# A change to a kernel

A Trainium2 kernel in raw Bass for eight cores. Each change is traced through the code before it is run; then its result is given, and at the end why.

## The inputs

From the reference program:

~~~python
kernel_name = 'mk_prb_d1_jaxref_4096_8fb84b'
def setup_inputs(seed: int = 0):
    np.random.seed(seed)
    _w = jnp.asarray
    def _L0_attn_setup():
        import jax, jax.numpy as jnp
        import numpy as np
        EMB = 4096
        HEADS = 32
        SCALE = 4
        D = EMB // HEADS
        HKV = HEADS // SCALE
        B, S = (2, 2048)
        key = jax.random.key(seed)
        ks = jax.random.split(key, 7)
        std = 0.02
        return {'x': jax.random.normal(ks[0], (B, S, EMB), jnp.float32), 'Wq': jax.random.normal(ks[1], (EMB, D, HEADS), jnp.float32) * std, 'bq': jnp.zeros((D, HEADS), jnp.float32), 'Wk': jax.random.normal(ks[2], (EMB, D, HKV), jnp.float32) * std, 'bk': jnp.zeros((D, HKV), jnp.float32), 'Wv': jax.random.normal(ks[3], (EMB, D, HKV), jnp.float32) * std, 'bv': jnp.zeros((D, HKV), jnp.float32)}
    _L0_attn_in = _L0_attn_setup()
    def _L0_ffn_setup():
        import jax, jax.numpy as jnp
        import numpy as np
        SCALING = 32.0 / 16.0
        def _dequantize(qweight, scales, zeros):
            high = (qweight >> 4).astype(jnp.float32)
            low = (qweight & 15).astype(jnp.float32)
            O, half = qweight.shape
            w = jnp.stack([high, low], axis=-1).reshape(O, half * 2)
            return w * scales.astype(jnp.float32)[:, None] + zeros.astype(jnp.float32)[:, None]
        key = jax.random.key(seed)
        ks = jax.random.split(key, 6)
        B, S, IN, OUT, R = (4, 2048, 4096, 4096, 16)
        x = jax.random.normal(ks[0], (B, S, IN), dtype=jnp.float32)
        qweight = jax.random.randint(ks[1], (OUT, IN // 2), 0, 256, dtype=jnp.int32)
        scales = (jax.random.uniform(ks[2], (OUT,), dtype=jnp.float32) * 0.01 + 0.0001).astype(jnp.float16)
        zeros = (jax.random.normal(ks[3], (OUT,), dtype=jnp.float32) * 0.05).astype(jnp.float16)
        lora_A = jax.random.normal(ks[4], (R, IN), dtype=jnp.float32) * (1.0 / np.sqrt(IN))
        lora_B = jax.random.normal(ks[5], (OUT, R), dtype=jnp.float32) * 0.01
        return {'x': x, 'qweight': qweight, 'scales': scales, 'zeros': zeros, 'lora_A': lora_A, 'lora_B': lora_B}
    _L0_ffn_in = _L0_ffn_setup()
    _d = {
        "L0_attn_x": _L0_attn_in["x"],
        "L0_attn_Wq": _L0_attn_in["Wq"],
        "L0_attn_bq": _L0_attn_in["bq"],
        "L0_attn_Wk": _L0_attn_in["Wk"],
        "L0_attn_bk": _L0_attn_in["bk"],
        "L0_attn_Wv": _L0_attn_in["Wv"],
        "L0_attn_bv": _L0_attn_in["bv"],
        "L0_ffn_qweight": _L0_ffn_in["qweight"],
        "L0_ffn_scales": _L0_ffn_in["scales"],
        "L0_ffn_zeros": _L0_ffn_in["zeros"],
        "L0_ffn_lora_A": _L0_ffn_in["lora_A"],
        "L0_ffn_lora_B": _L0_ffn_in["lora_B"],
    }
    _x0 = _d["L0_attn_x"]
    _d["L0_attn_x"] = jax.random.normal(jax.random.fold_in(jax.random.key(seed), 1), (1, 16384, 4096), dtype=_x0.dtype)
    del _x0
    return _d
~~~

## The kernel

This version passes the check below. Parts that the changes do not touch are left out, as marked.

~~~python
import numpy as np
import ml_dtypes
from contextlib import ExitStack
import concourse.bass as bass
import concourse.mybir as mybir
import concourse.bass_utils as _bu
from concourse.bass_utils import run_bass_kernel_spmd
if not getattr(_bu, "_ldw_patched", False):
    _orig_run_command = _bu.run_command
    def _run_command_ldw(cmd, *a, **kw):
        try:
            cmd = ["--enable-ldw-opt=true" if c == "--enable-ldw-opt=false" else c
                   for c in cmd]
        except TypeError:
            pass
        return _orig_run_command(cmd, *a, **kw)
    _bu.run_command = _run_command_ldw
    _bu._ldw_patched = True
F32 = mybir.dt.float32
BF16 = mybir.dt.bfloat16
F16 = mybir.dt.float16
FP8 = mybir.dt.float8e4
I32 = mybir.dt.int32
U8 = mybir.dt.uint8
AF = mybir.ActivationFunctionType
ALU = mybir.AluOpType
AX = mybir.AxisListType
BF = ml_dtypes.bfloat16
NCORES = 8
TOKC = 2048
MT = TOKC // 128
KT = 32
FNB = 8
NU = FNB * MT
NG = TOKC // 16
NH = 2 * NG
INVSQ = 0.08838834764831845
EPS = 1e-5
XS = 512.0
DENSE = (NU - MT) * KT
S0 = 40
HP = 13
AT_MT = 6
AT_LONG = AT_MT + 1
LEAD = 96
TAIL = 160
def hit(s, off, period, n):
    q, r = divmod(s - off, period)
    return q if r == 0 and 0 <= q < n else None
def phased(s, phase, period=HP):
    return s + (S0 + phase - s) % period
def unit_end(u):
    return 32 * (u - MT + 1) + (28 if u % MT == MT - 2 else 0)
def x_slot(u):
    return low_slot(u - 3) + 22 if u >= MT + 3 else -90 + 32 * (u - MT)
def scale_slot(u):
    s = unit_end(u) + 1
    return s if (s - S0) % HP in range(1, AT_MT + 1) else phased(s, 2)
def low_slot(u):
    if u < MT:
        return -1000
    if u % MT == MT - 2:
        ready = scale_slot(u) + 5
        return phased(ready, 0) if ready < S0 + HP * (NH - 1) else unit_end(u) + 18
    ready = scale_slot(u) + 5
    k = -(-(ready - S0) // (2 * HP)) * 2
    return S0 + HP * max(k, 2) if k <= NH else unit_end(u) + 18
def long_slot(p):
    return S0 + HP * p + AT_LONG
NPER = DENSE // HP + 12
STEPS = {}
_scaled = {(scale_slot(u) - S0) // HP for u in range(MT, NU)
           if (scale_slot(u) - S0) % HP > 2}
def _place(step, first, last):
    free = [p for p in range(first, last) if p not in STEPS]
    calm = [p for p in free[:2] if p not in _scaled]
    p = (calm or free)[0]
    STEPS[p] = [step]
    return p
# ... lines 80 to 94 left out
STEP_AT = {long_slot(p): v for p, v in STEPS.items()}
OUT_AT = {v[1:]: s for s, l in STEP_AT.items() for v in l if v[0] == "out"}
RECIP_OF = {s: v[1] for s, l in STEP_AT.items() for v in l if v[0] == "recip"}
OUT_OF = {s: m for (m, i), s in OUT_AT.items() if i == 3}
SPLIT_AT = {v[1]: s for s, l in sorted(STEP_AT.items()) for v in l if v[0] == "split"}
def og_slot(m):
    return OUT_AT[m, 3]
def direct(u):
    return low_slot(u) + 7 > og_slot(u % MT) + 35
RAW_AT = {SPLIT_AT[n - 2] + 10: n for n in range(18, 64)}
SCALE_AT = {}
for _u in range(MT, NU):
    SCALE_AT.setdefault(scale_slot(_u), []).append(_u)
LOW_AT = {}
for _u in range(MT, NU):
    LOW_AT.setdefault(low_slot(_u), []).append(_u)
X_AT = {}
for _u in range(MT + 1, NU):
    X_AT.setdefault(x_slot(_u), []).append(_u)
DIRECT = [u for u in range(NU) if direct(u) and u % MT < MT - 1]
FIXUP = [u for m in range(MT - 1) for u in range(m, NU, MT) if not direct(u)]
LAST = [u for u in range(MT - 1, NU, MT) if not direct(u)]
LAST_AT = {OUT_AT[MT - 1, i // 2] + 3 + 5 * (i % 2): u for i, u in enumerate(LAST)}
FIX_LOAD = {}
FIX_ADD = {}
# ... lines 120 to 137 left out
ADDS = []
for _u in range(NU):
    ADDS.append((ADDS[-1] if ADDS else 0) + (2 if direct(_u) else 1))
def build_program():
    nc = bass.Bass("TRN2", target_bir_lowering=False)
    xin = nc.dram_tensor("xin", [TOKC, 4096], F32, kind="ExternalInput").ap()
    wq = nc.dram_tensor("wq", [8192, 2048], F32, kind="ExternalInput").ap()
    wk = nc.dram_tensor("wk", [256, 16384], F32, kind="ExternalInput").ap()
    wv = nc.dram_tensor("wv", [256, 16384], F32, kind="ExternalInput").ap()
    qt = nc.dram_tensor("qt", [8192, 1024], I32, kind="ExternalInput").ap()
    aaug = nc.dram_tensor("aaug", [128, 544], F32, kind="ExternalInput").ap()
    lorabt = nc.dram_tensor("lorabt", [16, 4096], F32, kind="ExternalInput").ap()
    bqin = nc.dram_tensor("bqin", [1, 4096], F32, kind="ExternalInput").ap()
    bkin = nc.dram_tensor("bkin", [1, 1024], F32, kind="ExternalInput").ap()
    bvin = nc.dram_tensor("bvin", [128, 8], F32, kind="ExternalInput").ap()
    scin = nc.dram_tensor("scin", [1, 4096], F16, kind="ExternalInput").ap()
    zrin = nc.dram_tensor("zrin", [1, 4096], F16, kind="ExternalInput").ap()
    identin = nc.dram_tensor("identin", [128, 128], BF16, kind="ExternalInput").ap()
    maskin = nc.dram_tensor("maskin", [128, 4], BF16, kind="ExternalInput").ap()
    selin = nc.dram_tensor("selin", [128, 512], BF16, kind="ExternalInput").ap()
    lscin = nc.dram_tensor("lscin", [17, 1], F32, kind="ExternalInput").ap()
    out_h = nc.dram_tensor("out", [TOKC, 4096], F32, kind="ExternalOutput").ap()
    wqs_d = nc.dram_tensor("wqs_d", [256, 16384], BF16, kind="Internal").ap()
    qd = nc.dram_tensor("qd", [TOKC, 1024], BF16, kind="Internal").ap()
    kd = nc.dram_tensor("kd", [TOKC, 1024], BF16, kind="Internal").ap()
    vd = nc.dram_tensor("vd", [4096, 512], BF16, kind="Internal").ap()
    bd = nc.dram_tensor("bd", [1, 2048], BF16, kind="Internal").ap()
    od = nc.dram_tensor("od", [TOKC, 1152], F32, kind="Internal").ap()
    ogd = nc.dram_tensor("ogd", [TOKC, 1024], BF16, kind="Internal").ap()
    with ExitStack() as ctx:
        psum = lambda *a: ctx.enter_context(nc.psum_tensor(*a))
        XB = 16512
        TB = XB + 131072
        def sb(name, shape, dtype, off):
            return nc.alloc_sbuf_tensor_at(name, shape, dtype, offset=off).ap()
        xnT = sb("xnT", [128, KT, TOKC], BF16, XB)
        ffw0 = sb("ffw0", [128, 2, 4, 2048], U8, TB)
        rawl = [sb(f"rawl{i}", [128, 1024], U8, TB + off) for i, off in
                enumerate([17472 + 1024 * i for i in range(6)] + [28672, 29696])]
        bqs = sb("bqs", [128, 4, 8], F32, TB + 80640)
        bks = sb("bks", [128, 8], F32, TB + 80768)
        bsum = sb("bsum", [128, 2, 8], BF16, TB + 80800)
        abf = sb("abf", [128, KT, 17], BF16, TB + 16384)
        tl = sb("tl", [128, 2, 512], F32, TB + 18432)
        xrl = sb("xrl", [128, 4, 512], F32, TB + 24576)
        xt0 = sb("xt0", [128, 4096], F32, TB + 32768)
        xt1 = sb("xt1", [128, 4096], F32, TB + 49152)
        xns = sb("xns", [128, 4096], BF16, TB + 65536)
        scl = sb("scl", [128, 512], F16, TB + 73728)
# ... lines 187 to 212 left out
        l1b = sb("l1b", [128, TOKC], BF16, TB + 75776)
# ... lines 214 to 216 left out
        mask = sb("mask", [128, 4], BF16, TB + 80896)
        bvs = sb("bvs", [128, 8], F32, TB + 80928)
        lsc = sb("lsc", [17, 1], F32, TB + 80960)
# ... lines 220 to 227 left out
        ps = psum("ps", [128, 2048], F32)
# ... lines 229 to 232 left out
        def sem(name):
            sems.append(ctx.enter_context(nc.semaphore("s_" + name)))
            return sems[-1]
        s_cst = sem("cst")
# ... lines 237 to 261 left out
        s_ws = sem("ws")
        s_wst = [sem("wst0"), sem("wst1")]
        s_abf = sem("abf")
        s_ones = sem("ones")
        s_lz = sem("lz")
        s_l1 = sem("l1")
        s_l1e = sem("l1e")
        s_rl = [sem(f"rl{i}") for i in range(8)]
        s_raw = [sem("raw0"), sem("raw1")]
        s_dq = sem("dq")
        s_fr = sem("fr")
        s_sc = [sem("sc0"), sem("sc1")]
        s_bz = [sem("bz0"), sem("bz1")]
# ... lines 275 to 309 left out
        def oct_free(e, o):
            blk_i, part = divmod(o, 4)
            if part < 3:
                e.wait_ge(s_wr, 3 * blk_i + part + 1)
            else:
                e.wait_ge(s_dm, 16 * (blk_i + 1))
        def sg_free(e, n):
            if n >= 2:
                e.wait_ge(s_sg[n % 2], 16 * (n // 2))
        def nth(u, n):
            return sum(1 for w in range(MT, u + 1) if w % n == u % n)
        def stored(e, u):
            if u < MT:
                e.wait_ge(s_yl[u % 4], 16 * (u // 4 + 1))
            else:
                e.wait_ge(s_y[u % 3], 16 * nth(u, 3))
        def out_rows(u):
            nb, m = divmod(u, MT)
            return out_h[m * 128:(m + 1) * 128, nb * 512:(nb + 1) * 512]
        def sp_prog(e):
            def wq_load(i):
                if i >= 2:
                    e.wait_ge(s_ws1, i - 1)
                    e.wait_ge(s_ws, i - 1)
                e.dma_start(out=wraw[:, i % 2, :],
                            in_=wq[i * 128:(i + 1) * 128, :]).then_inc(s_wa[i % 2], 16)
            def wq_store(q):
                nb, r = divmod(q, 16)
                e.wait_ge(s_ws, 2 * q + 2)
                e.dma_start(out=wqs_d[nb * 128:(nb + 1) * 128, r * 1024:(r + 1) * 1024],
                            in_=wsum[:, q % 2].rearrange("p k n -> p (k n)")
                            ).then_inc(s_wst[q % 2], 16)
            def wq_next(i):
                if i + 2 < 64:
                    wq_load(i + 2)
                if i % 2 == 1:
                    wq_store(i // 2)
            def y_store(u):
                e.wait_ge(s_add, u + 1)
                e.dma_start(out=out_rows(u), in_=xrl[:, u % 4, :]).then_inc(s_yl[u % 4], 16)
# ... lines 350 to 385 left out
            def kq_load(b):
                if b >= 2:
                    e.wait_ge(s_B, 8 * (b - 1))
                for dst, src in ((kst, kd), (qst, qd)):
                    rows = src[b * 64:(b + 1) * 64, :].rearrange(
                        "(s t) (g d) -> (t g) s d", s=4, g=8)
                    e.dma_start(out=dst[:, b % 2], in_=rows).then_inc(s_kl[b % 2], 16)
            def v_load(m):
                if m >= 2:
                    e.wait_ge(s_av, 16 * (m - 1))
                rows = vd.rearrange("(b t c p) n -> b t p c n", b=2, t=4, c=4)
                for b in range(2):
                    e.dma_start(out=vt[:, m % 2, 4 * b:4 * b + 4, :],
                                in_=rows[b, m // 4][:, :, m % 4 * 128:(m % 4 + 1) * 128]
                                ).then_inc(s_v[m % 2], 16)
            def x_load(u):
                nb, m = divmod(u, MT)
                if u >= MT + 3:
                    stored(e, u - 3)
                e.dma_start(out=xr[:, u % 3, :],
                            in_=xin[m * 128:(m + 1) * 128, nb * 512:(nb + 1) * 512]
                            ).then_inc(s_xr[u % 3], 16)
# ... lines 408 to 467 left out
        def pe_prog(e):
            def turn(m):
                for q in range(4):
                    e.wait_ge(s_xn, 2 * m + 1 + q // 2)
                    if m >= 1:
                        e.wait_ge(s_tv if q < 2 else s_ta, 2 * (m - 1) + q % 2 + 1)
                    for t in range(8):
                        k = 8 * q + t
                        ins = e.transpose(pt[q][:, t * 128:(t + 1) * 128],
                                          xns[:, k * 128:(k + 1) * 128], ident)
                    ins.then_inc(s_tp, 1)
            def bank0(u):
                b = (u + 2) % 3
                return ps[:, b * 512:(b + 1) * 512]
            def bank_free(n):
                if n < 3:
                    e.wait_ge(s_t2, MT - 2 + n)
                elif n == 3:
                    e.wait_ge(s_l1e, MT)
                else:
                    p = n - 4
                    if p < 32:
                        e.wait_ge(s_kq, p + 1)
                    elif p < 64:
                        e.wait_ge(s_ve, p - 31)
                    else:
                        e.wait_ge(s_kq, p - 31)
            def oct_ready(o):
                e.wait_ge(s_wl[o % 6], 16 * (o // 6 + 1))
            e.wait_ge(s_cst, 64)
            def low_rank_0(u):
                e.wait_ge(s_t1, u + 1)
                e.wait_ge(s_l1e, u + 1)
                if u == 0:
                    e.wait_ge(s_bzl, 32)
                e.matmul(bank0(u), l1b[:, u * 128:(u + 1) * 128], bzl,
                         start=True, stop=True, skip_group_check=True).then_inc(s_l2, 1)
            for m in range(MT + 1):
                if m < MT:
                    turn(m)
                if m >= 1:
                    u = m - 1
                    e.wait_ge(s_tv, 2 * m)
                    e.wait_ge(s_ta, 2 * m)
                    if u == 0:
                        e.wait_ge(s_abf, 16)
                    else:
                        e.wait_ge(s_l1e, u)
                    for k in range(KT):
                        ins = e.matmul(ps[0:17, 1536:1664], abf[:, k, :],
                                       xnT[:, k, u * 128:(u + 1) * 128],
                                       start=(k == 0), stop=(k == KT - 1))
                    ins.then_inc(s_l1, 1)
                    if u >= 3:
                        e.wait_ge(s_t2, u - 2)
                    for c in range(8):
                        if u == 0:
                            e.wait_ge(s_dq, c + 1)
                        if c == 4 and u >= 1:
                            low_rank_0(u - 1)
                        for q in range(4):
                            k = 2 * c + q % 2 + 16 * (q // 2)
                            ins = e.matmul(bank0(u), xnT[:, k, u * 128:(u + 1) * 128],
                                           ffw0[:, c // 4, c % 4,
                                                q * 512:(q + 1) * 512].bitcast(FP8),
                                           start=(c == 0 and q == 0), stop=(c == 7 and q == 3),
                                           skip_group_check=True)
                    ins.then_inc(s_main, 1)
            def dense_tokens(blk_i):
                for mg in range(4):
                    for o in range(4):
# ... lines 539 to 541 left out
                        for mm in range(4):
# ... lines 543 to 546 left out
                            for kk in range(8):
                                k = 8 * o + kk
                                ins = e.matmul(ps[:, mm * 512:(mm + 1) * 512],
                                               xnT[:, k, m * 128:(m + 1) * 128],
                                               ring[:, (oo + 4) % 6 * 8 + kk, :],
                                               start=(k == 0), stop=(k == KT - 1))
                            if o == 3:
                                ins.then_inc(s_dm, 1)
                            if n == 1 and o == 0:
                                low_rank_0(MT - 1)
                        if mg == 3 and o < 3:
                            ins.then_inc(s_wr, 1)
            def dense_heads(blk_i):
                for tg in range(4):
                    for o in range(4):
# ... lines 562 to 564 left out
                        for ct in range(4):
# ... lines 566 to 574 left out
                            if o == 3:
                                ins.then_inc(s_dm, 1)
                        if tg == 3 and o < 3:
                            ins.then_inc(s_wr, 1)
            dense_tokens(0)
            dense_tokens(1)
# ... lines 581 to 584 left out
            def dense(s):
                nb, r = divmod(s + 512, 512)
                if r < 448:
                    m, j = divmod(r, 32)
                    c, q = divmod(j, 4)
                else:
                    c, j = divmod(r - 448, 8)
                    m, q = 14 + j // 4, j % 4
                u = nb * MT + m
                if c == 0 and q == 0:
                    if u >= MT + 3:
                        e.wait_ge(s_t2, u - 2)
                    else:
                        e.wait_ge(s_tv, 2 * MT)
                        e.wait_ge(s_ta, 2 * MT)
                if m == 0 and q == 0:
                    e.wait_ge(s_dq, 8 * nb + c + 1)
                k = 2 * c + q % 2 + 16 * (q // 2)
                hb = 2 * nb - 1 + c // 4
                ins = e.matmul(pd[u % 3][:, :], xnT[:, k, m * 128:(m + 1) * 128],
                               ffw[:, hb % 3, c % 4, q * 512:(q + 1) * 512].bitcast(FP8),
                               start=(c == 0 and q == 0), stop=(c == 7 and q == 3),
                               skip_group_check=True)
                if c == 7 and q == 3:
                    ins.then_inc(s_main, 1)
                elif m == 15 and q == 3 and c < 4:
                    ins.then_inc(s_fr, 1)
            def low_rank(u):
                nb, m = divmod(u, MT)
                e.wait_ge(s_t1, u + 1)
                if m == 0:
                    e.wait_ge(s_bz[nb % 2], 32 * ((nb - 1) // 2 + 1))
                e.matmul(pd[u % 3][:, :], l1b[0:17, m * 128:(m + 1) * 128], bz[:, nb % 2, :],
                         start=True, stop=True, skip_group_check=True).then_inc(s_l2, 1)
            def scores(H):
                g, hh = divmod(H, 2)
# ... lines 621 to 625 left out
                for j in (2 * hh, 2 * hh + 1):
                    ins = e.matmul(ps[:, j * 512:(j + 1) * 512],
                                   qst[32 * j:32 * j + 32, (g // 4) % 2, g % 4, :],
                                   kbd[32 * j:32 * j + 32].rearrange("p i e -> p (i e)"),
                                   start=True, stop=True, skip_group_check=True)
                ins.then_inc(s_A, 1)
            def turn_max(H):
                hh = H % 2
                e.wait_ge(s_mx, H + 1)
                e.matmul(ps[:, hh * 1024:hh * 1024 + 128], mx[:, hh, :], ident,
                         start=True, stop=True, skip_group_check=True).then_inc(s_mt, 1)
            def scores_t(H):
                g, hh = divmod(H, 2)
# ... lines 639 to 647 left out
                for i in range(4):
                    for j in (2 * hh, 2 * hh + 1):
                        ins = e.matmul(ps[:, j * 512 + i * 128:j * 512 + (i + 1) * 128],
                                       sel[32 * j:32 * j + 32, i, :], mts[32 * j:32 * j + 32, :],
                                       start=False, stop=True, skip_group_check=True)
                ins.then_inc(s_B, 1)
            def values(H):
                g, hh = divmod(H, 2)
# ... lines 656 to 665 left out
                for j in (2 * hh, 2 * hh + 1):
                    for i in range(4):
                        t = 4 * j + i
                        ins = e.matmul(pa[32 * i:32 * i + 9, j * 128:(j + 1) * 128],
                                       vt[:, m % 2, :, (g % 8) * 16 + t],
                                       et[:, t * 128:(t + 1) * 128],
                                       start=True, stop=True, skip_group_check=True)
                ins.then_inc(s_av, 1)
            for s in range(DENSE + TAIL):
                k = hit(s, S0, HP, NH + 2)
                if k is not None:
                    if k >= 2:
                        values(k - 2)
# ... lines 679 to 682 left out
                H = hit(s, S0 + AT_MT, HP, NH)
                if H is not None:
                    turn_max(H)
                for u in LOW_AT.get(s, ()):
                    low_rank(u)
                if s < DENSE:
                    dense(s)
        def dve_prog(e):
            def tile_stats(m):
                if m >= 1:
                    e.wait_ge(s_st, 3 * m)
                for j in range(8):
                    if j % 2 == 0:
                        e.wait_ge(s_x[m % 2][j // 2], 16 * (m // 2 + 1))
                    ins = e.bn_stats(out=stats[:, j, :], in_=xt[m % 2][:, j * 512:(j + 1) * 512])
                ins.then_inc(s_st, 1)
                e.wait_ge(s_st, 3 * m + 1)
                e.bn_aggr(out=mv, in_=stats).then_inc(s_st, 1)
                e.wait_ge(s_st, 3 * m + 2)
                if m >= 1:
                    e.wait_ge(s_xn, 2 * m)
                e.wait_ge(s_sq, m + 1)
                e.reciprocal(rstd[:, 0:1], std).then_inc(s_st, 1)
                e.wait_ge(s_st, 3 * m + 3)
                e.tensor_scalar(rstd[:, 1:2], mv[:, 0:1], rstd[:, 0:1], -1.0, ALU.mult,
                                ALU.mult).then_inc(s_rs, 1)
            def tile_evict(m):
                for q in range(2):
                    e.wait_ge(s_tp, 4 * m + q + 1)
                    e.tensor_copy(xnT[:, 8 * q:8 * q + 8, m * 128:(m + 1) * 128],
                                  pt[q].rearrange("p (k t) -> p k t", k=8)).then_inc(s_tv, 1)
            def kq_evict(n):
                blk_i = n // 16
                e.wait_ge(s_dm, n + 1)
                if n == 0:
                    e.wait_ge(s_bl, 16)
                sg_free(e, n)
                e.tensor_tensor(stg[:, n % 2, :], ps[:, (n % 4) * 512:(n % 4 + 1) * 512],
                                bias[:, blk_i if blk_i < 2 else blk_i - 2, :],
                                ALU.add).then_inc(s_kq, 1)
            def wq_sum1(i):
                e.wait_ge(s_wa[i % 2], 16 * (i // 2 + 1))
                e.tensor_tensor(wraw[:, i % 2, 0:1024], wraw[:, i % 2, 0:1024],
                                wraw[:, i % 2, 1024:2048], ALU.add).then_inc(s_ws1, 1)
            def wq_sum2(i):
                q = i // 2
                e.wait_ge(s_ws1, i + 1)
                if i % 2 == 0 and q >= 2:
                    e.wait_ge(s_wst[q % 2], 16 * (q // 2))
                e.tensor_tensor(wsum[:, q % 2, i % 2, :], wraw[:, i % 2, 0:512],
                                wraw[:, i % 2, 512:1024], ALU.add).then_inc(s_ws, 1)
            def split_0(n):
                e.wait_ge(s_rl[n], 16)
                src = rawl[n]
                e.tensor_scalar(ffw0[:, n // 4, n % 4, 0:1024], src, 4, None,
                                ALU.logical_shift_right)
                e.tensor_scalar(ffw0[:, n // 4, n % 4, 1024:2048], src, 15, None,
                                ALU.bitwise_and).then_inc(s_dq, 1)
            def split(n, half):
# ... lines 742 to 744 left out
                if half == 1:
                    e.tensor_scalar(ffw[:, hb % 3, c % 4, 1024:2048], src, 15, None,
                                    ALU.bitwise_and).then_inc(s_dq, 1)
                    return
                e.wait_ge(s_raw[n % 2], 16 * (n // 2 - 3))
                if nb == 1:
                    e.wait_ge(s_dm, 80)
                elif c < 4:
                    if nb >= 3:
                        e.wait_ge(s_main, 16 * (nb - 1))
                    else:
                        e.wait_ge(s_dm, 96)
                else:
                    e.wait_ge(s_fr, 4 * (nb - 2) + c - 3)
                e.tensor_scalar(ffw[:, hb % 3, c % 4, 0:1024], src, 4, None,
                                ALU.logical_shift_right)
            def lora_evict(m):
                if m == 0:
                    e.wait_ge(s_cst, 64)
                    e.wait_ge(s_lz, 2)
                e.wait_ge(s_l1, m + 1)
                e.tensor_scalar(l1b[0:17, m * 128:(m + 1) * 128], ps[0:17, 1536:1664], lsc[:, 0:1],
                                None, ALU.mult).then_inc(s_l1e, 1)
            def scale_0(u):
                e.wait_ge(s_main, u + 1)
                if u == 0:
                    e.wait_ge(s_scl, 16)
                if u >= 2:
                    e.wait_ge(s_add, u - 1)
                b = (u + 2) % 3
                e.tensor_tensor(tl[:, u % 2, :], ps[:, b * 512:(b + 1) * 512], scl,
                                ALU.mult).then_inc(s_t1, 1)
            def add_low_0(u):
                e.wait_ge(s_l2, u + 1)
                e.wait_ge(s_t1, u + 1)
                b = (u + 2) % 3
                e.tensor_tensor(tl[:, u % 2, :], ps[:, b * 512:(b + 1) * 512], tl[:, u % 2, :],
                                ALU.add).then_inc(s_t2, 1)
            tile_stats(0)
            e.wait_ge(s_br, 32)
            e.tensor_scalar(bsum[:, 0, :], bks, XS, None, ALU.mult).then_inc(s_bias, 1)
            e.tensor_tensor(bqs[:, 0:2, :], bqs[:, 0:2, :], bqs[:, 2:4, :],
                            ALU.add).then_inc(s_bias, 1)
            e.wait_ge(s_bias, 2)
            e.tensor_tensor(bqs[:, 0, :], bqs[:, 0, :], bqs[:, 1, :],
                            ALU.add).then_inc(s_bias, 1)
            e.wait_ge(s_bias, 3)
            e.tensor_scalar(bsum[:, 1, :], bqs[:, 0, :], XS, None,
                            ALU.mult).then_inc(s_bias, 1)
            tile_stats(1)
            tile_evict(0)
            for n in range(5):
# ... lines 797 to 800 left out
            for m in range(1, MT + 2):
                if 3 <= m <= MT:
                    tile_evict(m - 1)
                if m >= 2:
                    scale_0(m - 2)
                if m + 1 < MT:
                    tile_stats(m + 1)
                if 1 <= m <= MT:
                    lora_evict(m - 1)
                if m >= 2:
                    add_low_0(m - 2)
            e.memset(mx, 0.0).then_inc(s_zero, 1)
            e.wait_ge(s_ta, 2 * MT)
            e.memset(pa[:, :], 0.0).then_inc(s_zero, 1)
# ... lines 815 to 840 left out
            def row_max(H):
                hh = H % 2
                e.wait_ge(s_A, H + 1)
                dst = mx[:, hh, 64 * hh:64 * hh + 64].rearrange("p (j c) -> p j c", j=2)[:, :, 0:4]
                e.reduce_max(dst, ps[:, hh * 1024:(hh + 1) * 1024].rearrange(
                    "p (j i e) -> p j i e", j=2, i=4), axis=AX.X).then_inc(s_mx, 1)
            def max_rows(H):
                hh = H % 2
                p0 = 64 * hh
                e.wait_ge(s_mt, H + 1)
                if H >= 2:
                    e.wait_ge(s_B, H - 1)
                mt = ps[p0:p0 + 64, hh * 1024:hh * 1024 + 128]
                e.tensor_copy(mts[p0:p0 + 64, :], mt).then_inc(s_r, 1)
            def scale(u):
                nb, m = divmod(u, MT)
                e.wait_ge(s_main, u + 1)
                if m == 0:
                    e.wait_ge(s_sc[nb % 2], 16 * ((nb - 1) // 2 + 1))
                if u >= MT + 2:
                    e.wait_ge(s_add, ADDS[u - 2])
                e.tensor_tensor(tt[:, u % 2, :], pd[u % 3][:, :], sc[:, nb % 2, :],
                                ALU.mult).then_inc(s_t1, 1)
            def add_low(u):
                e.wait_ge(s_l2, u + 1)
                e.wait_ge(s_t1, u + 1)
                e.tensor_tensor(tt[:, u % 2, :], pd[u % 3][:, :], tt[:, u % 2, :],
                                ALU.add).then_inc(s_t2, 1)
            def attn_recip(m):
                e.wait_ge(s_od, 16 * (m + 1))
                e.reciprocal(ods[:, 8, :], ods[:, 8, :]).then_inc(s_og, 1)
# ... lines 872 to 884 left out
            for s in range(DENSE + TAIL):
                H = hit(s, S0 + 1, HP, NH)
                if H is not None:
                    row_max(H)
                H = hit(s, S0 + AT_MT + 1, HP, NH)
                if H is not None:
                    max_rows(H)
                for u in SCALE_AT.get(s, ()):
# ... lines 893 to 895 left out
                for what, n, *part in STEP_AT.get(s, ()):
                    if what == "split":
                        split(n, *part)
                    elif what == "recip":
                        attn_recip(n)
                    else:
                        attn_out(n, *part)
        def act_prog(e):
            e.dma_start(out=ident, in_=identin).then_inc(s_cst, 16)
            e.dma_start(out=mask, in_=maskin).then_inc(s_cst, 16)
            e.dma_start(out=bvs, in_=bvin).then_inc(s_cst, 16)
            e.dma_start(out=lsc, in_=lscin).then_inc(s_cst, 16)
            e.dma_start(out=bks, in_=bkin.rearrange("o (p c) -> p (o c)", p=128)
                        ).then_inc(s_br, 16)
            e.dma_start(out=bqs, in_=bqin.rearrange("o (j p c) -> p (o j) c", j=4, p=128)
                        ).then_inc(s_br, 16)
            e.wait_ge(s_eps, 1)
            e.activation(lnc[:, 4:5], epsc, AF.Sqrt)
            for m in range(MT):
# ... lines 915 to 933 left out
            def kq_store(n):
                blk_i, r = divmod(n, 16)
                dst, nb = (kd, blk_i) if blk_i < 2 else (qd, blk_i - 4)
                e.wait_ge(s_kq, n + 1 if blk_i < 2 else n - 31)
                e.dma_start(out=dst[r * 128:(r + 1) * 128, nb * 512:(nb + 1) * 512],
                            in_=stg[:, n % 2, :]).then_inc(s_sg[n % 2], 16)
            for n in range(32):
                kq_store(n)
            e.wait_ge(s_cst, 64)
            for n in range(32, 64):
                vb, r = divmod(n - 32, 16)
                tg, ct = divmod(r, 4)
                h = 4 * vb + ct
                e.wait_ge(s_dm, n + 1)
                sg_free(e, n)
                e.activation(stg[:, n % 2, :], ps[:, (n % 4) * 512:(n % 4 + 1) * 512],
                             AF.Identity, bias=bvs[:, h:h + 1], scale=1.0 / XS).then_inc(s_ve, 1)
                e.wait_ge(s_ve, n - 31)
# ... lines 952 to 955 left out
            def exps(H):
                hh = H % 2
                e.wait_ge(s_B, H + 1)
                if H >= 2:
                    e.wait_ge(s_av, H - 1)
                e.activation(et[:, hh * 1024:(hh + 1) * 1024],
                             ps[:, hh * 1024:(hh + 1) * 1024], AF.Exp,
                             scale=INVSQ / (XS * XS)).then_inc(s_ex, 1)
            def evict_av(g):
                e.wait_ge(s_av, 2 * g + 2)
                if g >= 1:
                    e.wait_ge(s_as, 64 * g)
                e.activation(avs, pa[:, :], AF.Identity).then_inc(s_ev, 1)
                e.wait_ge(s_ev, g + 1)
                rows = od[g * 16:(g + 1) * 16, :].rearrange(
                    "(j i) (h d) -> i h j d", i=4, h=9)
                for i in range(4):
                    e.dma_start(out=rows[i],
                                in_=avs[32 * i:32 * i + 9, :].rearrange("h (j d) -> h j d", j=4)
                                ).then_inc(s_as, 16)
            for s in range(DENSE + TAIL):
                H = hit(s, S0 + HP + 1, HP, NH)
# ... lines 978 to 992 left out
        def pool_prog(e):
            e.memset(epsc, EPS / (XS * XS)).then_inc(s_eps, 1)
            e.memset(bzl, 0.0).then_inc(s_lz, 1)
            e.memset(l1b, 0.0).then_inc(s_lz, 1)
            def raw_load_0(n):
                e.dma_start(out=rawl[n], in_=qt[n * 128:(n + 1) * 128, :]).then_inc(s_rl[n], 16)
            def octet(o):
                a = (o + 4) % 6
                blk_i, part = divmod(o, 4)
                if o < 16:
                    src, nb = (wk, blk_i) if blk_i < 2 else (wv, blk_i - 2)
                else:
                    src, nb = wqs_d, blk_i - 4
                    for i in range(2):
                        e.wait_ge(s_wst[i], 16 * (8 * nb + 2 * part + 2))
                e.dma_start(out=ring[:, a * 8:(a + 1) * 8, :].rearrange("p k n -> p (k n)"),
                            in_=src[nb * 128:(nb + 1) * 128, part * 4096:(part + 1) * 4096]
                            ).then_inc(s_wl[o % 6], 16)
            def oct_landed(o):
                e.wait_ge(s_wl[o % 6], 16 * (o // 6 + 1))
            def keep_x(m):
                e.wait_ge(s_x[m % 2][0], 16 * (m // 2 + 1))
                if m >= 4:
                    stored(e, m - 4)
                e.tensor_copy(xrl[:, m % 4, :], xt[m % 2][:, 0:512]).then_inc(s_cp, 1)
            def add_x_0(u):
                e.wait_ge(s_t2, u + 1)
                e.wait_ge(s_cp, u + 1)
                e.tensor_tensor(xrl[:, u % 4, :], xrl[:, u % 4, :], tl[:, u % 2, :],
                                ALU.add).then_inc(s_add, 1)
            keep_x(0)
            e.wait_ge(s_x[0][3], 16)
            for n in range(2):
                raw_load_0(n)
            e.dma_start(out=abf.rearrange("p k r -> p (k r)"), in_=aaug).then_inc(s_abf, 16)
            e.wait_ge(s_x[1][1], 16)
            for n in range(2, 8):
                raw_load_0(n)
            keep_x(1)
            e.wait_ge(s_lz, 2)
            e.dma_start(out=bzl[0:16, :], in_=lorabt[:, 0:512]).then_inc(s_bzl, 16)
            e.dma_start(out=bzl[16:17, :], in_=zrin[:, 0:512]).then_inc(s_bzl, 16)
            e.wait_ge(s_dq, 8)
            for m in range(1, MT + 2):
                if m + 1 < MT:
                    keep_x(m + 1)
# ... lines 1039 to 1047 left out
                if m >= 2:
                    add_x_0(m - 2)
            e.wait_ge(s_l1, MT)
            e.wait_ge(s_add, MT)
            oct_landed(3)
# ... lines 1053 to 1061 left out
            def raw_load(n):
                if n >= 2:
                    e.wait_ge(s_dq, n - 1)
                e.dma_start(out=raw[:, n % 2, :],
                            in_=qt[n * 128:(n + 1) * 128, :]).then_inc(s_raw[n % 2], 16)
            def bz_load(nb):
                if nb >= 3:
                    e.wait_ge(s_l2, 16 * (nb - 1))
                e.dma_start(out=bz[0:16, nb % 2, :],
                            in_=lorabt[:, nb * 512:(nb + 1) * 512]).then_inc(s_bz[nb % 2], 16)
                e.dma_start(out=bz[16:17, nb % 2, :],
                            in_=zrin[:, nb * 512:(nb + 1) * 512]).then_inc(s_bz[nb % 2], 16)
            e.wait_ge(s_ws, 64)
            bz_load(1)
            bz_load(2)
            for n in range(8, 18):
                raw_load(n)
            e.wait_ge(s_dm, 96)
            e.memset(vt[:, :, 8, :], 1.0).then_inc(s_ones, 1)
            e.wait_ge(s_cst, 64)
            def diagonal(g, dst, src, prior, prior_n):
                b = g // 4
                e.wait_ge(s_kl[b % 2], 32 * (b // 2 + 1))
                if g >= 1:
                    e.wait_ge(prior, prior_n)
                e.tensor_tensor(dst, src[:, b % 2, g % 4, :].unsqueeze(1).broadcast_to([128, 4, 128]),
                                mask[:, 0:4].unsqueeze(2).broadcast_to([128, 4, 128]),
                                ALU.mult).then_inc(s_kb, 1)
            def add_x(u):
# ... lines 1091 to 1107 left out
            def add_og(u):
                nb, m = divmod(u, MT)
                i = FIXUP.index(u)
                e.wait_ge(s_fl[i % 4], 16 * (i // 4 + 1))
                e.wait_ge(s_og, 5 * m + 2 + nb // 2)
                y = fy[i % 4].rearrange("p (c j) -> p c j", j=4)
                e.tensor_tensor(y, y, og[:, nb * 128:(nb + 1) * 128].unsqueeze(2).broadcast_to(
                    [128, 128, 4]), ALU.add).then_inc(s_fx, 1)
            def add_last(u):
                nb = u // MT
                i = LAST.index(u)
                e.wait_ge(s_zl[i], 16)
                e.wait_ge(s_og, 5 * (MT - 1) + 2 + nb // 2)
                y = fz[i].rearrange("p (c j) -> p c j", j=4)
                e.tensor_tensor(y, y, og[:, nb * 128:(nb + 1) * 128].unsqueeze(2).broadcast_to(
                    [128, 128, 4]), ALU.add).then_inc(s_zx, 1)
# ... lines 1124 to 1148 left out
def _host_layouts(Wq, bq, Wk, bk, Wv, bv, qweight, lora_A, lora_B):
# ... lines 1150 to 1163 left out
    qt_t = qweight.T.reshape(8, 2, 128, 8, 512).transpose(3, 0, 2, 1, 4).reshape(8192, 1024)
    a_aug = np.ones((4096, 17), dtype=np.float32)
    a_aug[:, 0:16] = lora_A[:, perm_i].T
    aaug_t = a_aug.reshape(32, 128, 17).transpose(1, 0, 2).reshape(128, 544)
    return dict(wq=np.ascontiguousarray(wq_t), wk=np.ascontiguousarray(wk_t),
                wv=np.ascontiguousarray(wv_t), bqin=np.ascontiguousarray(bq_p),
                bkin=np.ascontiguousarray(bk_p), bvin=np.ascontiguousarray(bv_p),
                qt=np.ascontiguousarray(qt_t), aaug=np.ascontiguousarray(aaug_t),
                lorabt=np.ascontiguousarray(lora_B.T))
def _constants():
    p = np.arange(128)
    mask = np.zeros((128, 4), dtype=np.float32)
    sel = np.zeros((128, 4, 128), dtype=np.float32)
    for i in range(4):
        mask[:, i] = (p // 8) % 4 == i
        sel[p % 32 == i, i, :] = -1.0
    lsc = np.full((17, 1), 2.0 / XS, dtype=np.float32)
    lsc[16] = 1.0 / XS
    return dict(identin=np.eye(128, dtype=BF), maskin=mask.astype(BF),
                selin=sel.reshape(128, 512).astype(BF), lscin=lsc)
def kernel(L0_attn_x, L0_attn_Wq, L0_attn_bq, L0_attn_Wk, L0_attn_bk, L0_attn_Wv,
           L0_attn_bv, L0_ffn_qweight, L0_ffn_scales, L0_ffn_zeros, L0_ffn_lora_A,
           L0_ffn_lora_B):
    shared = _host_layouts(np.asarray(L0_attn_Wq), np.asarray(L0_attn_bq),
                           np.asarray(L0_attn_Wk), np.asarray(L0_attn_bk),
                           np.asarray(L0_attn_Wv), np.asarray(L0_attn_bv),
                           np.asarray(L0_ffn_qweight), np.asarray(L0_ffn_lora_A),
                           np.asarray(L0_ffn_lora_B))
    shared.update(_constants())
    shared["scin"] = np.ascontiguousarray(np.asarray(L0_ffn_scales).reshape(1, 4096))
    shared["zrin"] = np.ascontiguousarray(np.asarray(L0_ffn_zeros).reshape(1, 4096))
    x2 = np.asarray(L0_attn_x).reshape(16384, 4096)
    in_maps = []
    for core in range(NCORES):
        m = dict(shared)
        m["xin"] = np.ascontiguousarray(x2[core * TOKC:(core + 1) * TOKC])
        in_maps.append(m)
    nc = build_program()
    res = run_bass_kernel_spmd(nc, in_maps, core_ids=list(range(NCORES)))
    out = np.concatenate([r["out"] for r in res.results], axis=0)
    return out.reshape(1, 16384, 4096)
~~~

## The check

Each version is built for the chip and then run in the instruction-level simulator with its race detector on. The run must end, and the outputs must be finite and agree with the reference within bounds. A version can fail by a data race, a semaphore race, a deadlock, NaN or inf, wrong values, a read of memory that it has not written, or a refusal by the build. The simulator fills memory that was never written with NaN and refuses most reads of bytes that still belong to an earlier tile.

## Change 1, to the kernel above

~~~diff
--- before.py
+++ after.py
@@ -155,6 +155,7 @@
     identin = nc.dram_tensor("identin", [128, 128], BF16, kind="ExternalInput").ap()
     maskin = nc.dram_tensor("maskin", [128, 4], BF16, kind="ExternalInput").ap()
     selin = nc.dram_tensor("selin", [128, 512], BF16, kind="ExternalInput").ap()
+    sumin = nc.dram_tensor("sumin", [128, 17], F32, kind="ExternalInput").ap()
     lscin = nc.dram_tensor("lscin", [17, 1], F32, kind="ExternalInput").ap()
     out_h = nc.dram_tensor("out", [TOKC, 4096], F32, kind="ExternalOutput").ap()
     wqs_d = nc.dram_tensor("wqs_d", [256, 16384], BF16, kind="Internal").ap()
@@ -177,6 +178,8 @@
         bqs = sb("bqs", [128, 4, 8], F32, TB + 80640)
         bks = sb("bks", [128, 8], F32, TB + 80768)
         bsum = sb("bsum", [128, 2, 8], BF16, TB + 80800)
+        l1p = sb("l1p", [128, 128], F32, TB + 79872)
+        sums = sb("sums", [128, 17], F32, TB + 81248)
         abf = sb("abf", [128, KT, 17], BF16, TB + 16384)
         tl = sb("tl", [128, 2, 512], F32, TB + 18432)
         xrl = sb("xrl", [128, 4, 512], F32, TB + 24576)
@@ -265,6 +268,8 @@
         s_ones = sem("ones")
         s_lz = sem("lz")
         s_l1 = sem("l1")
+        s_lp = sem("lp")
+        s_ls = sem("ls")
         s_l1e = sem("l1e")
         s_rl = [sem(f"rl{i}") for i in range(8)]
         s_raw = [sem("raw0"), sem("raw1")]
@@ -494,7 +499,7 @@
                         e.wait_ge(s_kq, p - 31)
             def oct_ready(o):
                 e.wait_ge(s_wl[o % 6], 16 * (o // 6 + 1))
-            e.wait_ge(s_cst, 64)
+            e.wait_ge(s_cst, 80)
             def low_rank_0(u):
                 e.wait_ge(s_t1, u + 1)
                 e.wait_ge(s_l1e, u + 1)
@@ -511,18 +516,26 @@
                     e.wait_ge(s_ta, 2 * m)
                     if u == 0:
                         e.wait_ge(s_abf, 16)
+                        e.wait_ge(s_lz, 3)
                     else:
                         e.wait_ge(s_l1e, u)
                     for k in range(KT):
-                        ins = e.matmul(ps[0:17, 1536:1664], abf[:, k, :],
+                        j = k % 4
+                        ins = e.matmul(ps[32 * j:32 * j + 17, 1536:1664], abf[:, k, :],
                                        xnT[:, k, u * 128:(u + 1) * 128],
-                                       start=(k == 0), stop=(k == KT - 1))
+                                       start=(k < 4), stop=(k >= KT - 4),
+                                       skip_group_check=True)
                     ins.then_inc(s_l1, 1)
                     if u >= 3:
                         e.wait_ge(s_t2, u - 2)
                     for c in range(8):
                         if u == 0:
                             e.wait_ge(s_dq, c + 1)
+                        if c == 3:
+                            e.wait_ge(s_lp, u + 1)
+                            e.matmul(ps[0:17, 1664:1792], sums, l1p,
+                                     start=True, stop=True,
+                                     skip_group_check=True).then_inc(s_ls, 1)
                         if c == 4 and u >= 1:
                             low_rank_0(u - 1)
                         for q in range(4):
@@ -688,10 +701,12 @@
                 if s < DENSE:
                     dense(s)
         def dve_prog(e):
-            def tile_stats(m):
+            def tile_stats(m, parts=None):
                 if m >= 1:
                     e.wait_ge(s_st, 3 * m)
                 for j in range(8):
+                    if j == 4 and parts is not None:
+                        parts_evict(parts)
                     if j % 2 == 0:
                         e.wait_ge(s_x[m % 2][j // 2], 16 * (m // 2 + 1))
                     ins = e.bn_stats(out=stats[:, j, :], in_=xt[m % 2][:, j * 512:(j + 1) * 512])
@@ -758,12 +773,17 @@
                     e.wait_ge(s_fr, 4 * (nb - 2) + c - 3)
                 e.tensor_scalar(ffw[:, hb % 3, c % 4, 0:1024], src, 4, None,
                                 ALU.logical_shift_right)
+            def parts_evict(m):
+                e.wait_ge(s_l1, m + 1)
+                if m >= 1:
+                    e.wait_ge(s_ls, m)
+                e.tensor_copy(l1p, ps[:, 1536:1664]).then_inc(s_lp, 1)
             def lora_evict(m):
                 if m == 0:
-                    e.wait_ge(s_cst, 64)
-                    e.wait_ge(s_lz, 2)
-                e.wait_ge(s_l1, m + 1)
-                e.tensor_scalar(l1b[0:17, m * 128:(m + 1) * 128], ps[0:17, 1536:1664], lsc[:, 0:1],
+                    e.wait_ge(s_cst, 80)
+                    e.wait_ge(s_lz, 3)
+                e.wait_ge(s_ls, m + 1)
+                e.tensor_scalar(l1b[0:17, m * 128:(m + 1) * 128], ps[0:17, 1664:1792], lsc[:, 0:1],
                                 None, ALU.mult).then_inc(s_l1e, 1)
             def scale_0(u):
                 e.wait_ge(s_main, u + 1)
@@ -780,6 +800,7 @@
                 b = (u + 2) % 3
                 e.tensor_tensor(tl[:, u % 2, :], ps[:, b * 512:(b + 1) * 512], tl[:, u % 2, :],
                                 ALU.add).then_inc(s_t2, 1)
+            e.memset(ps[:, 1536:1664], 0.0).then_inc(s_lz, 1)
             tile_stats(0)
             e.wait_ge(s_br, 32)
             e.tensor_scalar(bsum[:, 0, :], bks, XS, None, ALU.mult).then_inc(s_bias, 1)
@@ -804,8 +825,10 @@
                 if m >= 2:
                     scale_0(m - 2)
                 if m + 1 < MT:
-                    tile_stats(m + 1)
-                if 1 <= m <= MT:
+                    tile_stats(m + 1, m - 1)
+                elif m <= MT:
+                    parts_evict(m - 1)
+                if m <= MT:
                     lora_evict(m - 1)
                 if m >= 2:
                     add_low_0(m - 2)
@@ -905,6 +928,7 @@
             e.dma_start(out=mask, in_=maskin).then_inc(s_cst, 16)
             e.dma_start(out=bvs, in_=bvin).then_inc(s_cst, 16)
             e.dma_start(out=lsc, in_=lscin).then_inc(s_cst, 16)
+            e.dma_start(out=sums, in_=sumin).then_inc(s_cst, 16)
             e.dma_start(out=bks, in_=bkin.rearrange("o (p c) -> p (o c)", p=128)
                         ).then_inc(s_br, 16)
             e.dma_start(out=bqs, in_=bqin.rearrange("o (j p c) -> p (o j) c", j=4, p=128)
@@ -939,7 +963,7 @@
                             in_=stg[:, n % 2, :]).then_inc(s_sg[n % 2], 16)
             for n in range(32):
                 kq_store(n)
-            e.wait_ge(s_cst, 64)
+            e.wait_ge(s_cst, 80)
             for n in range(32, 64):
                 vb, r = divmod(n - 32, 16)
                 tg, ct = divmod(r, 4)
@@ -1029,7 +1053,7 @@
             for n in range(2, 8):
                 raw_load_0(n)
             keep_x(1)
-            e.wait_ge(s_lz, 2)
+            e.wait_ge(s_lz, 3)
             e.dma_start(out=bzl[0:16, :], in_=lorabt[:, 0:512]).then_inc(s_bzl, 16)
             e.dma_start(out=bzl[16:17, :], in_=zrin[:, 0:512]).then_inc(s_bzl, 16)
             e.wait_ge(s_dq, 8)
@@ -1078,7 +1102,7 @@
                 raw_load(n)
             e.wait_ge(s_dm, 96)
             e.memset(vt[:, :, 8, :], 1.0).then_inc(s_ones, 1)
-            e.wait_ge(s_cst, 64)
+            e.wait_ge(s_cst, 80)
             def diagonal(g, dst, src, prior, prior_n):
                 b = g // 4
                 e.wait_ge(s_kl[b % 2], 32 * (b // 2 + 1))
@@ -1179,7 +1203,8 @@
         sel[p % 32 == i, i, :] = -1.0
     lsc = np.full((17, 1), 2.0 / XS, dtype=np.float32)
     lsc[16] = 1.0 / XS
-    return dict(identin=np.eye(128, dtype=BF), maskin=mask.astype(BF),
+    sums = (p[:, None] % 32 == np.arange(17)[None, :]).astype(np.float32)
+    return dict(sumin=sums, identin=np.eye(128, dtype=BF), maskin=mask.astype(BF),
                 selin=sel.reshape(128, 512).astype(BF), lscin=lsc)
 def kernel(L0_attn_x, L0_attn_Wq, L0_attn_bq, L0_attn_Wk, L0_attn_bk, L0_attn_Wv,
            L0_attn_bv, L0_ffn_qweight, L0_ffn_scales, L0_ffn_zeros, L0_ffn_lora_A,
~~~

### Trace

1. Hunks in order.
 - `sumin` is a new fp32 [128,17] input. `l1p` (512 B at TB+79872) and `sums` (68 B at TB+81248) are new SBUF tensors. `s_lp` and `s_ls` are new semaphores.
 - PE: `s_cst` 64→80; at u=0 a wait `s_lz` 3; the 32 rank-17 matmuls go to `ps[32*j:32*j+17, 1536:1664]`; at c=3 a fp32 matmul of `sums` and `l1p` goes to `ps[0:17, 1664:1792]`.
 - DVE: `tile_stats` takes `parts`; `parts_evict` is new; `lora_evict` reads columns 1664:1792 and waits `s_ls`; a memset of `ps[:, 1536:1664]` is added; the loop is reworked.
 - Act: a fifth `s_cst` DMA, later wait 80. Pool: `s_lz` 3, `s_cst` 80. Host: `sumin`.

2. Space. TB = 16512+131072 = 147584. `l1b` is 2048 bf16 = 4096 B, ending at TB+79872, exactly where `l1p` begins; `l1p` ends at TB+80384, below `bqs` at TB+80640. `sums` spans TB+81248..81316, so it ends at byte 228900 of 229376. It fits. `lsc` ends at TB+80964. Some names are declared in lines left out (187-212, 214-216, 220-227), so an overlap with one of them cannot be read here. One candidate is `mx`: as a bf16 operand with two 128-column halves it would take 512 B. If it lay over `l1p`, `e.memset(mx, 0.0)` follows DVE's `lora_evict(15)`, which waited `s_ls` 16, the last read of `l1p`; that would be ordered.

3. Semaphore totals. `s_cst` receives 5×16 = 80 and every printed wait is 80. A wait left at 64 could be met by four of five DMAs; the printed ones in PE, DVE, Act and Pool were all moved. `s_lz` receives two Pool memsets and one DVE memset, total 3; the printed waits are 3, so no subset meets them. The DVE memset is ahead of `tile_stats(0)` and waits for nothing, so Pool's `s_lz` 3 cannot stick.

4. Accumulation flags. k=0..3 carry `start` for j=0..3; k=4..31 accumulate; k=28..31 carry `stop`. Does the start at j=1 wipe the bits of j=0? The Trainium skill's PSUM page gives the zero region as bank × written quadrants, so the four groups sit in four distinct quadrants (0-16, 32-48, 64-80, 96-112). Each gets eight products, all 32 k covered once. The sum matmul also has `start=True` in bank 3, quadrant 0, and clears that quadrant's bits. It is issued at c=3, after all 32 matmuls of u, and u+1 begins again with `start`. No open group loses its bits.

5. Unwritten rows. `parts_evict` copies all 128 partitions, and rows 17-31 of each quadrant are never a matmul output. The added memset puts zeros there; PE waits `s_lz` 3 before its first matmul, and DVE's first copy waits `s_l1` 1, so the memset precedes the read through PE. Matmuls leave inactive rows' data alone. `sums[p,r]` is 1 for p%32==r with r<17, hence rows 17-31 are multiplied by 0 and are finite. The result is the sum over the four partial rows, as intended.

6. Operand legality. Output start partitions 0/32/64/96 with K=128 are the shape that `values` already uses (`pa[32 * i:32 * i + 9, ...]`). lhsT [128,17] and rhs [128,128], both fp32 in SBUF, give [17,128], 512 B in bank 3. An fp32 matmul loads its own weights. The file forces `--enable-ldw-opt=true`; how that treats an fp32 matmul the Trainium skill does not say, and no printed rule forbids it. DVE memset and copy on fp32 PSUM are legal.

7. Overwrites and bank 3.
 - `l1p` rewritten for m: `s_ls` ≥ m, so sum m-1 has read it.
 - Columns 1536:1664 rewritten for u: PE already waited `s_lp` u at c=3 of u-1, and `s_l1e` u.
 - Columns 1664:1792 rewritten: `s_l1e` u means `lora_evict(u-1)` is done.
 - DVE and PE in bank 3: between `s_l1` and `s_lp` PE writes only bank (u+2)%3, that is 0-2; between `s_ls` and `s_l1e` the same, since the next bank 3 matmul waits `s_l1e`. No collision. `s_l1` sits on the last of 32 matmuls, and matmuls complete in program order.
 - The later dense use of bank 3, `bank_free(3)`, waits `s_l1e` 16.

8. Deadlock, first trip. DVE m=1: `tile_stats(2, 0)` runs four `bn_stats`, then waits `s_l1` 1. PE m=1: `turn(1)` needs `s_xn` 3 and 4 (stats of tile 1, done before the loop), `s_tv` 2 and `s_ta` 2; then parts 0 need tile 0 evicted, `s_abf`, `s_lz`. No DVE work beyond the stop is needed. PE c=0..2 needs `s_dq` 1..3; the splits are partly left out but lie before the DVE loop, and Pool's `s_dq` 8 is unchanged. At c=3 `s_lp` 1 is met, `s_ls` 1 follows, and `lora_evict(0)` proceeds.

9. Middle trip m=7. DVE: `tile_evict(6)`, `scale_0(5)` (needs `s_main` 6, whose c=3 needs `s_lp` 6 from m=6), then in `tile_stats(8, 6)` waits `s_l1` 7. PE m=7: `turn(7)` needs stats of tile 7 (DVE m=6) and eviction of tile 6 by DVE (done) and by Act; parts 6 need `s_l1e` 6 (DVE m=6). Then c<3 needs `s_t2` 4 (`add_low_0(3)`, DVE m=5). Next `lora_evict(6)` needs `s_ls` 7, met; PE c=4 `low_rank_0(5)` needs `s_t1` 6 and `s_l1e` 6, met; `add_low_0(5)` gets `s_l2` 6.
   New question: could Act evict tile 6 only after a square root for tile 8? That would make a cycle, as stats of tile 8 now stop for PE. Act's loop body is left out; the printed lines demand only tiles 6 and 7 of Act at this point, and no printed line ties those to tile 8.

10. Last trips. m=14 does stats 15 with parts 13; m=15 and 16 take the `elif` for parts 14 and 15; m=17 does neither, and only `scale_0(15)` and `add_low_0(15)`. Sixteen `s_lp`, `s_ls`, `s_l1e`. `low_rank_0(15)` in `dense_tokens(0)` finds `s_l1e` 16.

11. The copy between `bn_stats` calls touches `ps` and `l1p`, not `stats`; the `s_st` counts are unchanged.

12. Weighing: no printed line yields a fault. The riskiest new access is the sum matmul's `start` in the bank of the partials, closed by `e.wait_ge(s_lp, u + 1)` and the next `s_l1e` wait. The residue is hidden buffer offsets, Act's order and fp32 under the load option. The forecast is a pass.

Verdict before the run: it passes the check (chance of passing: 79 in 100).

### Result

The version passed the check. It also gave the right result on a Trainium2 chip.

## Why change 1 passed

A near version failed with a data race:

~~~text
PsumBankConflict: PSUM bank conflict (core 0): PE WRITE(ps) and the earlier DVE READ(ps) both use PSUM bank 7, partitions 0-31, and nothing orders them: the earlier instruction is DVE instruction #60 and engine PE is only synchronized with DVE instructions through #59.
Prior Instruction I-17992 : DVE TensorScalarPtr out=[dt.bfloat16@l1b_98_set:[[2048, 17], [1, 128]]] in=[dt.float32@ps_set+1664:[[2048, 17], [1, 128]], dt.float32@lsc_104_set:[[1, 17], [1, 1]]] op0=AluOpType.mult reverse0=False op1=AluOpType.bypass reverse1=False apply_transpose=False is_tensor_scalar_addr=False is_scalar_tensor_tensor=False is_tensor_tensor_scan=False negate_second_output=False  update:S[s_l1e]++1
[cut]
~~~

From that version to this one:

~~~diff
--- before.py
+++ after.py
@@ -519,5 +519,5 @@
                         e.wait_ge(s_lz, 3)
                     else:
-                        e.wait_ge(s_lp, u)
+                        e.wait_ge(s_l1e, u)
                     for k in range(KT):
                         j = k % 4
@@ -534,6 +534,4 @@
                         if c == 3:
                             e.wait_ge(s_lp, u + 1)
-                            if u >= 1:
-                                e.wait_ge(s_l1e, u)
                             e.matmul(ps[0:17, 1664:1792], sums, l1p,
                                      start=True, stop=True,
~~~

The place most easily broken is PSUM bank 3 of `ps` (bank 7 in the message's numbering), which the partials (columns 1536:1664) and the new sum output (1664:1792) share. DVE's `lora_evict(u-1)` reads `ps[0:17, 1664:1792]` while PE's next partial matmuls write `ps[32 * j:32 * j + 17, 1536:1664]`: different columns, but the same bank, and for j=0 the same partitions 0-31. The passing version holds the first of those matmuls with `e.wait_ge(s_l1e, u)`, which `lora_evict(u-1)` raises.

The near version waited `e.wait_ge(s_lp, u)` there, and `s_l1e` only at c=3. `s_lp` is raised by `parts_evict(u-1)`, the copy ahead of `lora_evict(u-1)` on DVE. The message fits: the earlier access is the TensorScalarPtr reading `ps_set+1664` that updates `s_l1e`, DVE #60, while PE is synchronized only through #59, the DVE instruction just before it. The output starts at offset 0 of `l1b`, so #60 is `lora_evict(0)`, and by the printed loop #59 is the last instruction of `tile_stats(2, 0)`, which comes after the copy; a wait for the copy therefore does not cover #60. The PE write is not printed in full; of PE's writes to that bank for u=1 in the near version only the partials go out without a wait on `s_l1e`, and the j=0 partial is the one in partitions 0-31.

The rule, in the message and in the Trainium skill's PSUM page, is that ordering goes by bank and 32-partition quadrant, not by column. The other direction closes too: `parts_evict(u)` waits `s_l1`, the sum matmul waits `s_lp`, and `lora_evict` waits `s_ls`.

The trace in hindsight. The forecast was right. Step 7 decided it: it names `s_l1e` as the wait that keeps the next partials out of bank 3 while DVE reads it. Step 7 is too narrow in one place: between `s_ls` and `s_l1e` PE may write not only bank (u+2)%3 but also bank (u+1)%3 in `low_rank_0(u-1)` and `pt` in the next `turn`; none of these is bank 3 of `ps`, so its conclusion stands. Step 9 left Act's order open because its loop body is left out; the pass settles that no cycle arises. Steps 2 and 6 left open hidden buffer offsets and the fp32 matmul under `--enable-ldw-opt=true`; the passing check and the right result on the chip settle both for this version. Step 8 rested in part on the left-out lines around the first splits, and the run bears it out.

To carry over. When a matmul output is moved to other columns of a PSUM bank that another engine reads, check that the next write to that bank and quadrant waits for the last reader, not only for the reader of its own columns.
